# A change to a kernel

A Trainium2 kernel in raw Bass. Each change is traced through the code before it is run; then its result is given, and at the end why.

## The inputs

From the reference program:

~~~python
kernel_name = 'mk_recurrent_d2_jaxref_r8_8e54d6'
~~~

The reference program's inputs, by name, type and shape:

~~~text
L0_attn_x: float32 [4, 512, 128]
L0_attn_w_q: float32 [128, 128]
L0_attn_b_q: float32 [128]
L0_attn_w_k: float32 [128, 128]
L0_attn_b_k: float32 [128]
L0_attn_w_v: float32 [128, 32]
L0_attn_b_v: float32 [32]
L0_attn_rms_q_w: float32 [8]
L0_attn_rms_k_w: float32 [8]
L0_attn_w_o: float32 [128, 128]
L0_attn_b_o: float32 [128]
L0_ffn_gate_w: float32 [128, 8]
L0_ffn_gate_b: float32 [8]
L0_ffn_w1: float32 [8, 128, 512]
L0_ffn_b1: float32 [8, 512]
L0_ffn_w2: float32 [8, 512, 128]
L0_ffn_b2: float32 [8, 128]
L1_attn_ln1_g: float32 [128]
L1_attn_ln1_b: float32 [128]
L1_attn_wq: float32 [128, 128]
L1_attn_bq: float32 [128]
L1_attn_wk: float32 [128, 128]
L1_attn_bk: float32 [128]
L1_attn_wv: float32 [128, 128]
L1_attn_bv: float32 [128]
L1_attn_wproj: float32 [128, 128]
L1_attn_bproj: float32 [128]
L1_attn_ln2_g: float32 [128]
L1_attn_ln2_b: float32 [128]
L1_attn_w1: float32 [128, 512]
L1_attn_b1: float32 [512]
L1_attn_w2: float32 [512, 128]
L1_attn_b2: float32 [128]
L1_ffn_gate_w: float32 [8, 128]
L1_ffn_gate_b: float32 [8]
L1_ffn_expert_bias: float32 [8]
L1_ffn_w1: float32 [8, 128, 512]
L1_ffn_b1: float32 [8, 512]
L1_ffn_w2: float32 [8, 512, 128]
L1_ffn_b2: float32 [8, 128]
~~~

## The kernel

This version passes the check below. Parts that the changes do not touch are left out, as marked.

~~~python
from contextlib import ExitStack
import concourse.bass as bass
import numpy as np
from concourse import mybir
F32 = mybir.dt.float32
BF16 = mybir.dt.bfloat16
ALU = mybir.AluOpType
ACT = mybir.ActivationFunctionType
AX = mybir.AxisListType
P = 128
D = 128
B, T = 4, 512
NT = T // P
NTT = B * NT
H, HD = 16, 8
NU = T // 64
NE, DF = 8, 512
FC = DF // P
WB = 2 * DF + FC + D
NXT = NTT + NE
NG = NXT // 2
# ... lines 22 to 35 left out
    "edges": (("shl", 3 * P), ("edge", 1024)),
}
PERIODS = range(1, 11)
# ... lines 39 to 45 stand in the diff
JOIN_AT = [at(4, 2), at(4, 8), at(5, 4), at(6, 2)]
# ... lines 47 to 53 stand in the diff
    def __call__(self, ins):
        self.n += 1
        ins.then_inc(self.sem, 1)
        self.eng.wait_ge(self.sem, self.n)
    def beside(self, ins):
        self.n += 1
        ins.then_inc(self.sem, 1)
    def meet(self):
        self.eng.wait_ge(self.sem, self.n)
class Bank:
    def __init__(self):
        self.held = None
    def take(self, eng, freed_by, count):
        if self.held is not None:
            eng.wait_ge(*self.held)
        self.held = (freed_by, count)
def flat(t):
    return t[:, :, :].rearrange("p n e -> p (n e)")
def block_kernel(nc, a, out, dbg):
    with ExitStack() as ctx:
# ... lines 74 to 78 left out
        ps_turn = ctx.enter_context(nc.psum_tensor("ps_turn", [P, 2, 512], F32))
        ps_proj = ctx.enter_context(nc.psum_tensor("ps_proj", [P, 2, 512], F32))
        SLOT = [ps_score[:, n, :] for n in range(2)]
        EX, ED, CT, M = ps_turn[:, 0, :], ps_turn[:, 1, :], ps_proj[:, 0, :], ps_proj[:, 1, :]
        blob = {}
        W = {}
        for name, fields in BLOBS.items():
            dt = BF16 if name in ("masks", "edges") else F32
            blob[name] = sb(name, [P, sum(n for _, n in fields)], dt)
            lo = 0
# ... lines 89 to 98 left out
        earlier = W["cnst"][:, 0:P]
# ... lines 100 to 106 left out
        xrT = sb("xrT", [P, B * T])
        q2raw = sb("q2raw", [P, B * T])
        s_out = sb("s_out", [P, NTT * D])
        moe = sb("moe", [P, NTT * D])
        spread = sb("spread", [P, B * T])
        tj = xrT[:, 3 * T:4 * T]
# ... lines 113 to 127 left out
        mstats = sb("mstats", [P, NT, 6])
# ... lines 129 to 204 left out
        hidden = q2raw[:, :].rearrange("p (c n) -> p c n", c=FC)
        x3 = a["x"].rearrange("b (t p) d -> p (b t) d", p=P)
        out3 = out.rearrange("b (t p) d -> p (b t) d", p=P)
# ... lines 208 to 228 left out
        dve_chain = sem("dve_chain")
# ... lines 230 to 243 left out
        j_e = sem("j_tanh")
        j_x = sem("j_joined")
        stored = sem("stored")
# ... lines 247 to 263 left out
        class Experts:
            def __init__(self):
                self.loaded = [sem(f"x_in_ring{n}") for n in range(2)]
                self.turned, self.kept = sem("x_turned"), sem("x_turned_kept")
                self.up, self.biased, self.hidden = sem("x_up"), sem("x_biased"), sem("x_hidden")
                self.down, self.y, self.y_biased = sem("x_down"), sem("x_y"), sem("x_y_biased")
                self.stored = sem("x_stored")
# ... lines 271 to 278 left out
            def store(self, sp, g):
                i = g % NG
                sp.wait_ge(self.y_biased, g + 1)
                sp.dma_start(sorted_y[2 * i * P:2 * (i + 1) * P, :].rearrange("(n p) d -> p n d", p=P),
                             ys[:, 2 * (g % 2):2 * (g % 2) + 2, :]).then_inc(self.stored, 16)
# ... lines 284 to 297 left out
            def pe_down(self, te, g, up_bank):
                te.wait_ge(self.hidden, g + 1)
# ... lines 300 to 310 left out
            def act_hidden(self, ac, g):
                ac.wait_ge(self.biased, 2 * g + 2)
                h_ = hT[:, :, :].rearrange("p n k -> p (n k)")
                nc.scalar.activation(h_, h_, ACT.Gelu if g < NG else ACT.Relu).then_inc(self.hidden, 1)
            def act_out(self, ac, g):
                ac.wait_ge(self.down, g + 1)
                if g >= 2:
                    ac.wait_ge(self.stored, 16 * (g - 1))
                nc.scalar.activation(ys[:, 2 * (g % 2):2 * (g % 2) + 2, :].rearrange("p n k -> p (n k)"),
                                     EX[:, 0:2 * P], ACT.Copy).then_inc(self.y, 1)
            def vec_bias(self, dv, g):
                for n, bank in enumerate((EX, ED)):
                    dv.wait_ge(self.up, 2 * g + n + 1)
                    if n == 0 and g >= 1:
                        dv.wait_ge(self.down, g)
                    nc.vector.tensor_tensor(hT[:, n, :].rearrange("p (c k) -> p c k", c=FC), bank.rearrange("p (c k) -> p c k", c=FC),
                                            b1s[:, 2 * (g % 2) + n, :, None].broadcast_to([P, FC, P]), ALU.add).then_inc(self.biased, 1)
            def pool_bias(self, po, g):
                po.wait_ge(self.y, g + 1)
                po.wait_ge(self.loaded[g % 2], 48 * (g // 2 + 1))
                at_ = slice(2 * (g % 2), 2 * (g % 2) + 2)
                nc.gpsimd.tensor_tensor(ys[:, at_, :], ys[:, at_, :], b2r[:, at_, :], ALU.add).then_inc(self.y_biased, 1)
        ex = Experts()
# ... lines 334 to 366 left out
        class Mlp:
            var, rstd, h = sem("m_var"), sem("m_rstd"), sem("m_h")
            tr, hT, up, act = sem("m_turned"), sem("m_turned_kept"), sem("m_up"), sem("m_hidden")
            b2, dn, out = sem("m_out_bias"), sem("m_down"), sem("m_out")
        f, g1, m1 = First, Second, Mlp
# ... lines 372 to 375 left out
        TILES = (1, 2, 3, 0)
# ... lines 377 to 380 left out
        def halves(m, w):
            lo = 64 * m + 32 * w
            return ((0, lo, 64),) if lo + 64 <= T else ((0, lo, 32), (32, 0, 32))
        def tensor_program(te):
            misc, exb, edb = Bank(), Bank(), Bank()
# ... lines 386 to 419 left out
            def values0(b):
                misc.take(te, f.v, b + 1)
                te.matmul(M[0:64, 0:32], xnT[:, b * T + T - 64:b * T + T], W["L0_wv"], start=True, stop=True)
                te.matmul(M[64:128, 0:32], xnT[:, b * T:b * T + 64], W["L0_wv"], start=True, stop=True)
                for u in range(1, NU):
                    ins = te.matmul(M[:, 32 * u:32 * u + 32], xnT[:, b * T + 64 * u - 64:b * T + 64 * u + 64],
                                    W["L0_wv"], start=True, stop=True)
                ins.then_inc(f.vp, 1)
# ... lines 428 to 474 left out
            def inverse_sum(b):
                te.wait_ge(f.inv, b + 1)
                misc.take(te, f.sinv, b + 1)
                te.matmul(M[:, 0:NT * H], ones[:, :], inv[:, :, :].rearrange("p t h -> p (t h)"), start=True, stop=True).then_inc(f.tot, 1)
            def turn_fitness(b):
                te.wait_ge(f.fit, 2 * b + 2)
                misc.take(te, f.fTs, b + 1)
                te.transpose(M[:, 0:P], fitshift[:, :], ident).then_inc(f.fT, 1)
            def spread_fitness(b):
                te.wait_ge(f.fTs, b + 1)
                misc.take(te, f.q2, b + 1)
                for t in range(NT):
                    ins = te.matmul(M[:, t * P:(t + 1) * P], fsel[:, t, :], fitT[0:64, :], start=True, stop=True)
                ins.then_inc(f.spread, 1)
# ... lines 489 to 542 left out
            def project_out(s, L, b, n):
                te.wait_ge(s.hTs, NT * b + n + 1)
                te.matmul(M[:, P:2 * P], headT[:, :], W[f"L{L}_wo"], start=True, stop=True).then_inc(s.op, 1)
# ... lines 546 to 566 left out
            def values1(b, c):
                misc.take(te, g1.v, 4 * b + 2 * c + 2)
                for m in range(4):
                    lo = b * T + 64 * (4 * c + m)
# ... lines 571 to 603 left out
            def turn_max(b):
                te.wait_ge(g1.mx, NU * (b + 1))
                misc.take(te, g1.shf, b + 1)
                te.transpose(M[:, 0:P], gm[:, b % 2, :], ident).then_inc(g1.shT, 1)
# ... lines 608 to 645 left out
            def mlp_turn(c):
                te.wait_ge(m1.h, NT * (c + 1))
                misc.take(te, m1.hT, c + 1)
                for t in range(NT):
                    ins = te.transpose(M[:, t * P:(t + 1) * P], hx[:, t * D:(t + 1) * D], ident)
                ins.then_inc(m1.tr, 1)
            def mlp_up(c, half):
                place = PLACE["up", 1, c, half]
                te.wait_ge(m1.hT, c + 1)
                slots[place].take(te, m1.act, FC * c + 2 * half + 2)
                for n in range(2):
                    ch = 2 * half + n
                    te.matmul(SLOT[place][:, n * T:(n + 1) * T], W["L1_mw1"][:, ch * P:(ch + 1) * P], hxT[:, :],
                              start=True, stop=True).then_inc(m1.up, 1)
            def mlp_down(c):
                te.wait_ge(m1.act, FC * (c + 1))
                misc.take(te, m1.out, c + 1)
                for t in range(NT):
# ... lines 664 to 670 stand in the diff
            project0(0, 1)
            turn_norm(0, 1)
            square_sums(0)
# ... lines 674 to 684 left out
            for p in PERIODS:
                b0, b1, c = p - 1, p - 5, p - 7
                for k in range(STEPS):
# ... lines 688 to 693 stand in the diff
                            turn_back(f, b0 - 1, u // 2 - 1)
                    if 0 <= b1 - 1 < B and u >= 0:
# ... lines 696 to 701 stand in the diff
                        scores1(b1, k)
                    if k == 0:
                        if 0 <= b0 - 2 < B:
# ... lines 705 to 718 stand in the diff
                        if k == 2:
# ... lines 720 to 734 stand in the diff
                        if s == JOIN_AT[n] + 3:
                            gates(1, n)
                        if s - PROJECT_AT[n] in (0, 1):
# ... lines 738 to 748 stand in the diff
                        if k == 5:
                            mlp_turn(c)
                        if k in (6, 7):
# ... lines 752 to 773 left out
        def scalar_program(ac):
            def keep_turned(L, c):
                n = B * L + c
                ac.wait_ge(n_tr, n + 1)
                nc.scalar.activation((xnT, xrT)[L][:, c * T:(c + 1) * T], ED, ACT.Copy).then_inc(n_xT, 1)
# ... lines 779 to 792 left out
            def tanh(b, n):
# ... lines 794 to 797 left out
                nc.scalar.activation(th[:, n % 2, :], SLOT[PLACE["p1", 0, b, n]], ACT.Tanh, scale=0.5).then_inc(f.th, 1)
            def exp(s, L, b, u):
# ... lines 800 to 803 left out
                elif L == 1:
                    ac.wait_ge(f.pv, NU * B)
# ... lines 806 to 822 left out
            def keep_in1(b, z):
# ... lines 824 to 829 left out
                nc.scalar.activation((q32, k32)[z][:, :], M, ACT.Identity, bias=fold[:, z:z + 1],
                                     scale=(float(HD) ** -0.5, 1.0)[z]).then_inc((g1.qe, g1.ke)[z], 1)
            def keep_values1(b, c):
                ac.wait_ge(g1.vp, 2 * b + c + 1)
                if c == 0:
                    if b < 2:
                        ac.wait_ge(g1.clear, b + 1)
                    else:
                        ac.wait_ge(g1.pv, NU * (b - 1))
                for w in range(2):
                    r = slice(64 * w, 64 * w + 64)
                    nc.scalar.activation(v[r, b % 2, 4 * c:4 * c + 4, :].rearrange("p m (h e) -> p m h e", e=18)[:, :, :, 9 * w:9 * w + 8],
# ... lines 842 to 856 stand in the diff
                    nc.scalar.activation(hidden[:, ch, :], SLOT[PLACE["up", 1, c, half]][:, n * T:(n + 1) * T], ACT.Gelu,
                                         bias=fold[:, 4 + ch:5 + ch]).then_inc(m1.act, 1)
            keep_turned(0, 0)
# ... lines 860 to 863 left out
            keep_turned(0, 2)
            keep_turned(0, 3)
            for p in PERIODS:
# ... lines 867 to 872 stand in the diff
                        exp(f, 0, b0 - 1, u)
                    if 0 <= b1 - 1 < B and u >= 0:
                        exp(g1, 1, b1 - 1, u)
                    if 0 <= b0 < B and k < NU:
# ... lines 877 to 882 left out
                    for n in range(B):
                        if s == JOIN_AT[n]:
                            join_tanh(0, n)
                        if s == JOIN_AT[n] + 2:
                            keep_turned(1, n)
                        if s - PROJECT_AT[n] in (0, 1):
                            keep_in1(n, s - PROJECT_AT[n])
# ... lines 890 to 901 left out
                    if 0 <= b1 - 1 < B:
                        if u in (5, 7):
# ... lines 904 to 919 stand in the diff
                        if 0 <= b1 - 1 < B:
                            keep_context(g1, b1 - 1, NT - 1)
        def vector_program(dv):
            st = Steps(dv, dve_chain)
            def norm_stats(L, c):
                if L == 0:
                    dv.wait_ge(x_in[c], 16)
                for t in range(c * NT, (c + 1) * NT):
                    st.beside(nc.vector.bn_stats(stats[:, t, :], x[:, t * D:(t + 1) * D]))
                st.meet()
                for t in range(c * NT, (c + 1) * NT):
                    st.beside(nc.vector.bn_aggr(mv[:, t, :], stats[:, t, :]))
                st.meet()
                v_ = mv[:, c * NT:(c + 1) * NT, 1]
                if L == 0:
                    nc.vector.tensor_scalar(var[:, c, 0, :], v_, LN_EPS, None, ALU.add).then_inc(n_var, 1)
                else:
# ... lines 937 to 939 left out
                    nc.vector.tensor_scalar(var[:, c, 1, :], lnt[:, :], LN_EPS, None, ALU.add).then_inc(n_var, 1)
            def normalise_x(L, c):
                dv.wait_ge(n_rstd, B * L + c + 1)
                if L == 1:
# ... lines 944 to 948 left out
                    for t in range(NT):
                        i = c * NT + t
                        nc.vector.tensor_scalar(xraw[:, t * D:(t + 1) * D], x[:, i * D:(i + 1) * D], mv[:, i, 0:1],
                                                rboth[:, c, t:t + 1], ALU.subtract, ALU.mult).then_inc(n_xr, 1)
                for t in range(NT):
                    i = c * NT + t
                    nc.vector.tensor_scalar(xn[:, i * D:(i + 1) * D], x[:, i * D:(i + 1) * D], mv[:, i, 0:1],
                                            rstd[:, c, 0, t:t + 1], ALU.subtract, ALU.mult).then_inc(n_xn, 1)
# ... lines 957 to 966 left out
            def keep_gates(L):
                dv.wait_ge(n_gp, B * (L + 1))
                bank = (CT, EX)[L][:, 0:P].rearrange("p (t e) -> p t e", e=NE)
                if L == 0:
                    dv.wait_ge(in_["second"], 16)
                    nc.vector.tensor_tensor(gate[:, :, :], bank, W["L0_gb"][:, None, :].broadcast_to([P, NTT, NE]), ALU.add).then_inc(n_gate, 1)
                    dv.wait_ge(n_gate, 1)
                else:
                    nc.vector.tensor_tensor(gate[:, :, :], bank, unscale[:, :, None].broadcast_to([P, NTT, NE]), ALU.mult).then_inc(n_gate, 1)
# ... lines 976 to 993 left out
            def tile_experts(L):
# ... lines 995 to 1003 left out
                st.beside(nc.vector.memset(first8[:, 0:1], 0.0))
                st(nc.vector.tensor_copy(first8[:, 1:NE], tiles8[:, 0:NE - 1]))
                got = running(first8, last8, NE, lambda t_, lo, hi: t_[:, lo:hi])
                st(nc.vector.tensor_tensor(count8[:, :], got[:, :], tiles8[:, :], ALU.add))
                st(nc.vector.tensor_tensor(reached[:, :, :], tile_no[:, :, None].broadcast_to([P, NXT, NE]),
                                           count8[:, None, :].broadcast_to([P, NXT, NE]), ALU.is_ge))
                st(nc.vector.tensor_reduce(expertf[:, :], reached[:, :, :], AX.X, ALU.add))
                nc.vector.tensor_scalar(expert[:, :], expertf[:, :], float(NE - 1), None, ALU.min).then_inc(r_exp, 1)
                return got
            def positions(first):
                st(nc.vector.tensor_scalar(tiles8[:, :], first[:, :], float(P), None, ALU.mult))
                st(nc.vector.tensor_tensor(before_tile[:, :, :], before_tile[:, :, :], tiles8[:, None, :].broadcast_to([P, NTT, NE]), ALU.add))
                st(nc.vector.tensor_tensor(before_tile[:, :, :], before_tile[:, :, :],
                                           ED[:, 0:P].rearrange("p (t e) -> p t e", e=NE), ALU.add))
                st(nc.vector.tensor_tensor(before_tile[:, :, :], before_tile[:, :, :], pick8b[:, :, :], ALU.mult))
# ... lines 1019 to 1037 stand in the diff
                    dv.wait_ge(f.rk, b)
                nc.vector.tensor_scalar(mean, M[:, 0:P], 1.0 / HD, RMS_EPS, ALU.mult, ALU.add).then_inc(f.mean, 1)
            def rms_inverse(b):
                dv.wait_ge(f.root, b + 1)
                st(nc.vector.reciprocal(root, root))
                st(nc.vector.tensor_tensor(rtmp, root, root, ALU.mult))
                st(nc.vector.tensor_tensor(rtmp, rtmp, mean, ALU.mult))
                st(nc.vector.tensor_scalar(rtmp, rtmp, -0.5, 1.5, ALU.mult, ALU.add))
                nc.vector.tensor_tensor(root, root, rtmp, ALU.mult).then_inc(f.rr, 1)
            def normalise(b, z):
                dv.wait_ge((f.rq, f.rk)[z], b + 1)
                full = (qn[b % 2], k32[:, :])[z]
                nc.vector.scalar_tensor_tensor(out=full, in0=(q32, k32)[z][:, :], scalar=rms[:, z:z + 1], in1=M,
                                               op0=ALU.mult, op1=ALU.mult).then_inc((f.qn, f.kn)[z], 1)
                dv.wait_ge((f.qn, f.kn)[z], b + 1)
                if b >= 1:
                    dv.wait_ge(*(q_packed0, k_packed0)[z](b - 1))
                split(dv, st, (qh, kh)[z], full, (f.qpart, f.kpart)[z], 3 * b)
            def reduce0(b, n):
                t, hf = n // 2, n % 2
                dv.wait_ge(f.th, NU * b + n + 1)
                nc.vector.tensor_reduce(gmx[b % 2][:, t, :].rearrange("p (a r) -> p a r", a=2)[:, :, 4 * hf:4 * hf + 4],
                                        SLOT[PLACE["p1", 0, b, n]].rearrange("p (a j k) -> p a j k", a=2, k=P),
                                        AX.X, ALU.max).then_inc(f.mx, 1)
                nc.vector.tensor_reduce(tsum[:, t, :].rearrange("p (a r) -> p a r", a=2)[:, :, 4 * hf:4 * hf + 4],
                                        th[:, n % 2, :].rearrange("p (a j k) -> p a j k", a=2, k=P),
                                        AX.X, ALU.add).then_inc(f.sum, 1)
            def keep_values0(b):
                dv.wait_ge(f.vp, b + 1)
                if b == 0:
                    dv.wait_ge(v0_made, 4)
                if b >= 2:
                    dv.wait_ge(f.pv, NU * (b - 1))
                nc.vector.tensor_tensor(v0[b % 2].rearrange("p u (g e) -> p u g e", e=32)[:, :, :, 0:8],
                                        M[:, 0:256].rearrange("p (u g e) -> p u g e", g=4, e=8),
                                        W["L0_bv"].rearrange("p (g e) -> p g e", e=8)[:, None, :, :].broadcast_to([P, NU, 4, 8]),
                                        ALU.add).then_inc(f.v, 1)
            def inverse(b):
                dv.wait_ge(f.sum, NU * b + NU)
                st(nc.vector.tensor_tensor(inv[:, :, :], tsum[:, :, :], tab_nm[:, :, None].broadcast_to([P, NT, H]), ALU.add))
                st(nc.vector.tensor_scalar(inv[:, :, :], inv[:, :, :], 1.0 / (2 * T), 1.0, ALU.mult, ALU.add))
                nc.vector.reciprocal(inv[:, :, :], inv[:, :, :]).then_inc(f.inv, 1)
            def fitness(b):
                dv.wait_ge(f.tot, b + 1)
                nc.vector.tensor_reduce(sinv[:, :], M[:, 0:NT * H].rearrange("p (t h) -> p h t", h=H), AX.X, ALU.add).then_inc(f.sinv, 1)
                dv.wait_ge(f.sinv, b + 1)
                st(nc.vector.reciprocal(sinv[:, :], sinv[:, :]))
                f_ = fitshift[:, 0:64].rearrange("p (h t) -> p t h", t=NT)
                nc.vector.tensor_tensor(f_, inv[:, :, :], sinv[:, None, :].broadcast_to([P, NT, H]), ALU.mult).then_inc(f.fit, 1)
                dv.wait_ge(f.fit, 2 * b + 1)
                nc.vector.scalar_tensor_tensor(out=fitshift[:, 64:128].rearrange("p (h t) -> p t h", t=NT), in0=gmx[b % 2], scalar=-1.0,
                                               in1=f_, op0=ALU.mult, op1=ALU.mult).then_inc(f.fit, 1)
            def turned_fitness(b):
                dv.wait_ge(f.fT, b + 1)
                nc.vector.tensor_copy(fitT[:, :], M[:, 0:P]).then_inc(f.fTs, 1)
                if b >= 1:
                    dv.wait_ge(f.q2ld, 288 * b)
                dv.wait_ge(f.fTs, b + 1)
                split(dv, st, sh3[64:128], fitT[64:128, :], f.shpart, 3 * b)
            def fit_q(b):
                dv.wait_ge(f.spread, b + 1)
                if b == 0:
                    dv.wait_ge(r_sorted, 16 * NTT)
                nc.vector.tensor_tensor(q2f[:, :], qn[b % 2], M, ALU.mult).then_inc(f.q2, 1)
                dv.wait_ge(f.q2, b + 1)
                split(dv, st, parts2, q2f[:, :], f.q2part, 3 * b)
            def normalise_head(b, t):
# ... lines 1105 to 1110 left out
                nc.vector.tensor_tensor(head[:, :].rearrange("p (g j e) -> p j g e", g=4, e=8), o[:, :, :, 0:8],
                                        wtot[:, :].rearrange("p (j g) -> p j g", g=4)[:, :, :, None].broadcast_to([P, 4, 4, 8]),
                                        ALU.mult).then_inc(f.hd, 1)
            def keep_out0(b, t):
                n = NT * b + t
                dv.wait_ge(f.op, n + 1)
                nc.vector.tensor_tensor(s_out[:, n * D:(n + 1) * D], M[:, P:2 * P], W["L0_bo"], ALU.add).then_inc(f.o, 1)
            def keep_folded():
# ... lines 1119 to 1124 left out
                nc.vector.tensor_scalar(fold[:, 0:1], fold[:, 0:1], float(HD) ** -0.5, None, ALU.mult).then_inc(g1.folded, 1)
            def keep_out_bias():
                dv.wait_ge(g1.fold, 2)
                nc.vector.tensor_tensor(bout[:, :], M[:, 0:D], W["L1_bo"], ALU.add).then_inc(g1.bo, 1)
                dv.wait_ge(g1.bo, 1)
                nc.vector.tensor_copy(fold[:, 3:4], fold[:, 2:3]).then_inc(g1.folded, 1)
            def split_in(b, z):
                dv.wait_ge((g1.qe, g1.ke)[z], b + 1)
                if b >= 1:
                    dv.wait_ge((g1.qld, g1.kld)[z], 192 * b)
                else:
                    dv.wait_ge(*(q_packed0, k_packed0)[z](B - 1))
                split(dv, st, (qh, kh)[z], (q32, k32)[z][:, :], (g1.qpart, g1.kpart)[z], 3 * b)
            def reduce1(b, m):
                dv.wait_ge(g1.sc1, NU * b + m + 1)
                nc.vector.tensor_reduce(gm[:, b % 2, :].rearrange("p (a m r) -> p a m r", a=2, m=NU)[:, :, m, :],
                                        SLOT[PLACE["p1", 1, b, m]].rearrange("p (a r k) -> p a r k", a=2, k=64),
                                        AX.X, ALU.max).then_inc(g1.mx, 1)
            def shift_parts(b):
                dv.wait_ge(g1.shT, b + 1)
                nc.vector.tensor_scalar(shf[:, :], M[:, 0:P], -1.0, None, ALU.mult).then_inc(g1.shf, 1)
                if b >= 1:
                    dv.wait_ge(g1.shst, 16 * b)
                else:
                    dv.wait_ge(f.q2ld, 288 * B)
                dv.wait_ge(g1.shf, b + 1)
                split(dv, st, sh3, shf[:, :], g1.shpart, 3 * b)
            def blend(b, t):
# ... lines 1153 to 1157 left out
                st(nc.vector.tensor_tensor(w_, w_, tab_w[:, t, None, :].broadcast_to([P, H, 2]), ALU.mult))
                if b >= 1 and t == 0:
                    dv.wait_ge(g1.ht, NT * b)
                nc.vector.tensor_tensor(blended[:, t, :, :].rearrange("p a (h e) -> p h a e", e=HD), o[:, :, :, 0:8],
                                        w_[:, :, :, None].broadcast_to([P, H, 2, 8]), ALU.mult).then_inc(g1.bl, 1)
            def keep_out1(b, n):
                dv.wait_ge(g1.op, NT * b + n + 1)
                if n == 0:
# ... lines 1166 to 1177 stand in the diff
                nc.vector.tensor_scalar(mvar[:, :], mmv[:, :, 1], LN_EPS, None, ALU.add).then_inc(m1.var, 1)
            def mlp_norm(c):
                dv.wait_ge(m1.rstd, c + 1)
                if c >= 1:
                    dv.wait_ge(m1.tr, c)
                for t in range(NT):
                    i = c * NT + t
# ... lines 1185 to 1191 stand in the diff
            norm_stats(0, 0)
            norm_stats(0, 1)
            normalise_x(0, 0)
# ... lines 1195 to 1197 left out
            st.beside(nc.vector.tensor_scalar(rms[:, 0:1], W["L0_rms"][:, 0:1], float(1 / np.sqrt(np.float32(HD))), None, ALU.mult))
# ... lines 1199 to 1201 left out
            mean_square(0)
            normalise_x(0, 3)
            rms_inverse(0)
            normalise(0, 0)
            normalise(0, 1)
# ... lines 1207 to 1210 left out
            positions(got)
            keep_out_bias()
            for p in PERIODS:
# ... lines 1214 to 1231 stand in the diff
                        keep_out0(b0 - 2, 2 + k)
                    if 0 <= b1 - 1 < B and u == 6:
# ... lines 1234 to 1267 stand in the diff
                    if s == ROUTE_AT + 1:
                        got = tile_experts(1)
                    if s == ROUTE_AT + 2:
                        positions(got)
                    if 0 <= c < B:
                        if k == 3:
# ... lines 1274 to 1285 stand in the diff
                if L == 0:
                    nc.gpsimd.tensor_tensor(rstd[:, c, 0, :], var[:, c, 0, :], neghalf[:, 0:NT], ALU.pow).then_inc(n_rstd, 1)
                else:
                    nc.gpsimd.tensor_tensor(rstd[:, c, :, :].rearrange("p a t -> p (a t)"), var[:, c, :, :].rearrange("p a t -> p (a t)"),
                                            neghalf[:, :], ALU.pow).then_inc(n_rstd, 1)
            def scatter(L):
                po.wait_ge(n_xn, NTT * (L + 1))
                po.wait_ge(r_pos, L + 1)
                for t in range(NTT):
                    po.indirect_dma_start(out=sorted_x, out_offset=bass.IndirectOffsetOnAxis(ap=pos[:, t:t + 1], axis=0),
                                          in_=xn[:, t * D:(t + 1) * D], in_offset=None).then_inc(r_sorted, 16)
            def gather(L):
                po.wait_ge(ex.stored, 16 * NG * (L + 1))
                for t in range(NTT):
                    po.indirect_dma_start(out=moe[:, t * D:(t + 1) * D], out_offset=None, in_=sorted_y,
                                          in_offset=bass.IndirectOffsetOnAxis(ap=pos[:, t:t + 1], axis=0)).then_inc(back[t // NT], 16)
            def residual(c):
                po.wait_ge(g1.bo, 1)
                po.wait_ge(j_x, c + 1)
                po.wait_ge(n_xn, NTT + NT * (c + 1))
                s4 = s_out[:, c * T:(c + 1) * T].rearrange("p (t d) -> p t d", d=D)
                x4 = xn[:, c * T:(c + 1) * T].rearrange("p (t d) -> p t d", d=D)
                nc.gpsimd.tensor_tensor(s4, x4, bout[:, None, :].broadcast_to([P, NT, D]), ALU.add).then_inc(g1.res, 1)
            def clear_values(z):
                if z == 0:
                    po.wait_ge(f.sc2, NU * 3)
                else:
                    po.wait_ge(f.pv, NU * B)
                po.memset(v[:, z, :, :], 0.0).then_inc(v_clear, 1)
                po.wait_ge(v_clear, 3 * z + 1)
# ... lines 1316 to 1318 left out
                po.wait_ge(v_clear, 3 * z + 3)
                po.sem_inc(g1.clear, 1)
            def mlp_root(c):
                po.wait_ge(m1.var, c + 1)
                nc.gpsimd.tensor_tensor(mrstd[:, :], mvar[:, :], neghalf[:, 0:NT], ALU.pow).then_inc(m1.rstd, 1)
            def mlp_bias(c):
                po.wait_ge(m1.h, NT * (c + 1))
                s4 = s_out[:, c * T:(c + 1) * T].rearrange("p (t d) -> p t d", d=D)
                nc.gpsimd.tensor_tensor(s4, s4, W["L1_mb2"][:, None, :].broadcast_to([P, NT, D]), ALU.add).then_inc(m1.b2, 1)
            po.memset(neghalf[:, :], -0.5).then_inc(made, 1)
            po.memset(ones[:, :], 1.0).then_inc(made, 1)
            po.memset(moe[:, 0:NXT // 2 * D], 0.0).then_inc(made, 1)
            for n in range(2):
                po.memset(v0[n], 0.0).then_inc(v0_made, 1)
            po.wait_ge(v0_made, 2)
            for n in range(2):
                po.memset(v0[n].rearrange("p u (g e) -> p u g e", e=32)[:, :, :, 8], 1.0).then_inc(v0_made, 1)
            po.wait_ge(made, 3)
            for c in range(B):
                root_norm(0, c)
            for h in range(2):
                po.dma_start(sorted_x[h * (NXT // 2) * P:(h + 1) * (NXT // 2) * P, :].rearrange("(n p) d -> p n d", p=P),
                             moe[:, 0:NXT // 2 * D].rearrange("p (n d) -> p n d", d=D)).then_inc(filled, 16)
            pack(po, K0[0], kh, K_TERMS, f.kpart, 0, f.kld0)
            po.wait_ge(filled, 32)
            scatter(0)
            po.wait_ge(g1.folded, 1)
            ln = W["L1_ln"]
            for w_, z in ((W["L1_wqk"], 0), (W["L1_wv"], 0), (W["L1_mw1"], 2)):
                nc.gpsimd.tensor_scalar(w_, w_, ln[:, z:z + 1], None, ALU.mult).then_inc(g1.scaled, 1)
            for p in PERIODS:
# ... lines 1350 to 1358 stand in the diff
                        residual(JOIN[s])
                    if s == at(5, 0):
                        clear_values(0)
                    if s == at(6, 0):
# ... lines 1363 to 1373 stand in the diff
                sp.dma_start(blob[name][:, :], src).then_inc(in_[name], 16)
            def load_x(b):
                sp.dma_start(x[:, b * T:(b + 1) * T].rearrange("p (n d) -> p n d", d=D), x3[:, b * NT:(b + 1) * NT, :]).then_inc(x_in[b], 16)
            def pack0(b, z):
                if b >= 1:
                    sp.wait_ge(*(q_packed0, k_packed0)[z](b - 1))
                if z == 0 and b >= 2:
                    sp.wait_ge(f.sc1, NU * (b - 1))
                if z == 1 and b >= 3:
                    sp.wait_ge(f.sc2, NU * (b - 2))
                pack(sp, (Q0, K0)[z][b], (qh, kh)[z], (Q_TERMS, K_TERMS)[z],
                     (f.qpart, f.kpart)[z], 3 * b, (f.qld, f.kld)[z])
            def pack_fit(b):
                if b >= 1:
                    sp.wait_ge(f.q2ld, 288 * b)
                    sp.wait_ge(f.sc2, NU * b)
# ... lines 1390 to 1403 left out
            def pack_shift(b):
                if b >= 1:
                    sp.wait_ge(g1.shld, 32 * b)
                    sp.wait_ge(g1.sc2, NU * b)
# ... lines 1408 to 1428 left out
            for p in PERIODS:
                b0, b1, c = p - 1, p - 5, p - 7
                for k in range(STEPS):
# ... lines 1432 to 1439 left out
                    if s in FIRST_LOADS:
# ... lines 1441 to 1443 left out
                        ex.load(sp, NG * L)
                        ex.load(sp, NG * L + 1)
                    if s - 2 in GROUP:
                        g = GROUP[s - 2]
                        ex.store(sp, g)
                        if g % NG + 2 < NG:
                            ex.load(sp, g + 2)
                    if 1 <= b0 + 1 < B and k in (6, 7):
                        pack0(b0 + 1, k - 6)
                    if 0 <= b0 < B and k == 10:
# ... lines 1454 to 1465 stand in the diff
            sync_program(sp)
        @block.vector
# ... lines 1468 to 1473 left out
        def _(po):
            gpsimd_program(po)
# ... lines 1476 to 1538 left out
    for L, q, k, v, o in ((0, "w_q", "w_k", "w_v", "w_o"), (1, "wq", "wk", "wv", "wproj")):
# ... lines 1540 to 1573 left out
~~~

## The check

Each version is built for the chip and then run in the instruction-level simulator with its race detector on. The run must end, and the outputs must be finite and agree with the reference within bounds. A version can fail by a data race, a semaphore race, a deadlock, NaN or inf, wrong values, a read of memory that it has not written, or a refusal by the build. The simulator fills memory that was never written with NaN and refuses most reads of bytes that still belong to an earlier tile.

## Change 1, to the kernel above

~~~diff
--- before.py
+++ after.py
@@ -39,7 +39,7 @@
 STEPS = 11
 def at(p, k):
     return STEPS * p + k
-GROUP_AT = [at(1, 6), at(1, 8), at(1, 10), at(2, 1), at(2, 3), at(2, 5), at(2, 7), at(2, 9), at(3, 0), at(3, 2), at(3, 4), at(3, 6),
+GROUP_AT = [at(1, 5), at(1, 7), at(1, 9), at(2, 0), at(2, 2), at(2, 4), at(2, 6), at(2, 8), at(2, 10), at(3, 1), at(3, 3), at(3, 5),
             at(7, 2), at(7, 4), at(7, 6), at(7, 8), at(7, 10), at(8, 1), at(8, 3), at(8, 5), at(8, 7), at(8, 9), at(9, 0), at(9, 2)]
 GROUP = {s: g for g, s in enumerate(GROUP_AT)}
 FIRST_LOADS = {at(1, 2): 0, at(7, 0): 1}
@@ -47,7 +47,6 @@
 JOIN = {s: c for c, s in enumerate(JOIN_AT)}
 PROJECT_AT = [at(4, 5), at(5, 1), at(6, 0), at(7, 0)]
 ROUTE_AT = at(6, 6)
-LAST_JOIN = {at(10, 0): 0, at(10, 1): 1, at(10, 2): 2, at(10, 10): 3}
 class Steps:
     def __init__(self, eng, sem):
         self.eng, self.sem, self.n = eng, sem, 0
@@ -664,7 +663,8 @@
                     for ch in range(FC):
                         ins = te.matmul(M[:, t * D:(t + 1) * D], hidden[:, ch, t * P:(t + 1) * P],
                                         W["L1_mw2"][:, ch * D:(ch + 1) * D], start=(ch == 0), stop=(ch == FC - 1))
-                ins.then_inc(m1.dn, 1)
+                    if t % 2 == 1:
+                        ins.then_inc(m1.dn, 1)
             te.wait_ge(in_["first"], 16)
             turn_norm(0, 0)
             project0(0, 0)
@@ -688,6 +688,13 @@
                     s, u = at(p, k), k - 3
                     if s in GROUP:
                         ex.pe_turn(te, GROUP[s], edb)
+                    if 0 <= b0 < B:
+                        if k == 8:
+                            inverse_sum(b0)
+                        if k == 10:
+                            spread_fitness(b0)
+                    if 0 <= b1 < B and k == 8:
+                        turn_max(b1)
                     if 0 <= b0 - 1 < B and u >= 0:
                         logits0(b0 - 1, u)
                         if u in (3, 5, 7):
@@ -696,6 +703,16 @@
                         logits1(b1 - 1, u)
                         if u in (3, 5, 7):
                             turn_back(g1, b1 - 1, u // 2 - 1)
+                    if 0 <= b0 - 1 < B and u in (4, 6):
+                        project_out(f, 0, b0 - 1, u // 2 - 2)
+                    if 0 <= b0 - 2 < B and k < 2:
+                        project_out(f, 0, b0 - 2, 2 + k)
+                    if 0 <= b1 - 1 < B and u == 6:
+                        project_out(g1, 1, b1 - 1, 0)
+                    if 0 <= b1 - 2 < B and k < 3:
+                        project_out(g1, 1, b1 - 2, 1 + k)
+                    if 0 <= b0 < B and k == 9:
+                        turn_fitness(b0)
                     if 0 <= b0 < B and k < NU:
                         scores0(b0, k)
                     if 0 <= b1 < B and k < NU:
@@ -705,14 +722,6 @@
                             turn_back(f, b0 - 2, 3)
                         if 0 <= b1 - 2 < B:
                             turn_back(g1, b1 - 2, 3)
-                    if 0 <= b0 - 1 < B and u in (4, 6):
-                        project_out(f, 0, b0 - 1, u // 2 - 2)
-                    if 0 <= b0 - 2 < B and k < 2:
-                        project_out(f, 0, b0 - 2, 2 + k)
-                    if 0 <= b1 - 1 < B and u == 6:
-                        project_out(g1, 1, b1 - 1, 0)
-                    if 0 <= b1 - 2 < B and k < 3:
-                        project_out(g1, 1, b1 - 2, 1 + k)
                     if 1 <= b0 + 1 < B:
                         if k < 2:
                             project0(b0 + 1, k)
@@ -720,15 +729,8 @@
                             square_sums(b0 + 1)
                         if k in (4, 5):
                             spread_rms(b0 + 1, k - 4)
-                    if 0 <= b0 < B:
-                        if k == 2:
-                            values0(b0)
-                        if k == 8:
-                            inverse_sum(b0)
-                        if k == 9:
-                            turn_fitness(b0)
-                        if k == 10:
-                            spread_fitness(b0)
+                    if 0 <= b0 < B and k == 3:
+                        values0(b0)
                     for n in range(B):
                         if s == JOIN_AT[n] + 2:
                             turn_norm(1, n)
@@ -738,11 +740,8 @@
                             project1(n, s - PROJECT_AT[n])
                     if s == ROUTE_AT + 1:
                         count_routes(1)
-                    if 0 <= b1 < B:
-                        if k in (2, 4):
-                            values1(b1, k // 2 - 1)
-                        if k == 8:
-                            turn_max(b1)
+                    if 0 <= b1 < B and k in (2, 4):
+                        values1(b1, k // 2 - 1)
                     if s in GROUP:
                         ex.pe_up(te, GROUP[s], exb, edb)
                     if 0 <= c < B:
@@ -842,15 +841,15 @@
                                          M[r, :].rearrange("p (m h e) -> p m h e", m=4, e=HD), ACT.Copy).then_inc(g1.v, 1)
             def join_tanh(L, c):
                 ac.wait_ge(back[c], 16 * NT * (L + 1))
-                if L + c > 0:
-                    ac.wait_ge(j_x, B * L + c)
-                nc.scalar.activation(tj, moe[:, c * T:(c + 1) * T], ACT.Tanh, scale=(1.0, 0.5)[L]).then_inc(j_e, 1)
+                if c > 0 or L == 1:
+                    ac.wait_ge(j_x, c if L == 0 else B)
+                nc.scalar.activation(tj if L == 0 else xrT[:, c * T:(c + 1) * T], moe[:, c * T:(c + 1) * T], ACT.Tanh, scale=(1.0, 0.5)[L]).then_inc(j_e, 1)
             def mlp_keep_turned(c):
                 ac.wait_ge(m1.tr, c + 1)
                 nc.scalar.activation(hxT[:, :], M, ACT.Copy).then_inc(m1.hT, 1)
             def mlp_hidden(c, half):
                 if c >= 1 and half == 0:
-                    ac.wait_ge(m1.dn, c)
+                    ac.wait_ge(m1.dn, 2 * c)
                 for n in range(2):
                     ch = 2 * half + n
                     ac.wait_ge(m1.up, FC * c + ch + 1)
@@ -867,6 +866,8 @@
                 b0, b1, c = p - 1, p - 5, p - 7
                 for k in range(STEPS):
                     s, u = at(p, k), k - 3
+                    if s - 2 in GROUP:
+                        ex.act_out(ac, GROUP[s - 2])
                     if s in GROUP:
                         ex.act_turn(ac, GROUP[s])
                     if 0 <= b0 - 1 < B and u >= 0:
@@ -904,16 +905,15 @@
                             keep_head(g1, b1 - 1, u // 2 - 2)
                         if u in (2, 4, 6):
                             keep_context(g1, b1 - 1, u // 2 - 1)
-                    if s in GROUP:
-                        ex.act_hidden(ac, GROUP[s])
                     if 0 <= b0 - 2 < B and k == 0:
                         keep_head(f, b0 - 2, 3)
                     if 0 <= b1 - 2 < B and k in (0, 1):
                         keep_head(g1, b1 - 2, 2 + k)
                     if s - 1 in GROUP:
-                        ex.act_out(ac, GROUP[s - 1])
-                    if s in LAST_JOIN:
-                        join_tanh(1, LAST_JOIN[s])
+                        ex.act_hidden(ac, GROUP[s - 1])
+                    if s == at(10, 0):
+                        for n in range(B):
+                            join_tanh(1, n)
                     if k == STEPS - 1:
                         if 0 <= b0 - 1 < B:
                             keep_context(f, b0 - 1, NT - 1)
@@ -1019,19 +1019,30 @@
                 st(nc.vector.tensor_reduce(posf[:, :], before_tile[:, :, :], AX.X, ALU.add))
                 nc.vector.tensor_copy(pos[:, :], posf[:, :]).then_inc(r_pos, 1)
             def join(L, c):
-                y, s_, x_ = (z[:, c * T:(c + 1) * T] for z in (moe, s_out, x))
+                y, s_, x_, t_ = (z[:, c * T:(c + 1) * T] for z in (moe, s_out, x, xrT))
                 dv.wait_ge(j_e, B * L + c + 1)
                 if L == 0:
                     dv.wait_ge(f.o, NT * (c + 1))
-                else:
-                    dv.wait_ge(m1.out, c + 1)
-                st(nc.vector.scalar_tensor_tensor(out=y, in0=tj, scalar=1.0, in1=y, op0=ALU.add, op1=ALU.mult))
-                st(nc.vector.tensor_tensor(y, y, s_, ALU.mult))
-                if L == 0:
+                    st(nc.vector.scalar_tensor_tensor(out=y, in0=tj, scalar=1.0, in1=y, op0=ALU.add, op1=ALU.mult))
+                    st(nc.vector.tensor_tensor(y, y, s_, ALU.mult))
                     nc.vector.tensor_tensor(x_, x_, y, ALU.add).then_inc(j_x, 1)
                 else:
-                    nc.vector.scalar_tensor_tensor(out=x_, in0=y, scalar=0.5, in1=x_, op0=ALU.mult, op1=ALU.add).then_inc(j_x, 1)
+                    dv.wait_ge(*((m1.out, c + 1) if c < B - 1 else (m1.b2, B)))
+                    st(nc.vector.scalar_tensor_tensor(out=y, in0=t_, scalar=1.0, in1=y, op0=ALU.add, op1=ALU.mult))
+                    st(nc.vector.tensor_tensor(s_, y, s_, ALU.mult))
+                    ins = nc.vector.scalar_tensor_tensor(out=x_, in0=s_, scalar=0.5, in1=x_, op0=ALU.mult, op1=ALU.add)
+                    if c == B - 1:
+                        st(ins)
+                        return
+                    ins.then_inc(j_x, 1)
                 dv.wait_ge(j_x, B * L + c + 1)
+            def last_out():
+                for h in range(2):
+                    lo = (B - 1) * T + h * 2 * D
+                    dv.wait_ge(m1.dn, 2 * B - 1 + h)
+                    st(nc.vector.scalar_tensor_tensor(out=s_out[:, lo:lo + 2 * D], in0=M[:, h * 2 * D:(h + 1) * 2 * D], scalar=0.5,
+                                                      in1=moe[:, lo:lo + 2 * D], op0=ALU.mult, op1=ALU.mult))
+                    nc.vector.tensor_tensor(x[:, lo:lo + 2 * D], x[:, lo:lo + 2 * D], s_out[:, lo:lo + 2 * D], ALU.add).then_inc(j_x, 1)
             def mean_square(b):
                 dv.wait_ge(f.ss, b + 1)
                 if b >= 1:
@@ -1166,12 +1177,9 @@
                     dv.wait_ge(g1.res, b + 1)
                 i = NT * b + TILES[n]
                 nc.vector.tensor_tensor(s_out[:, i * D:(i + 1) * D], s_out[:, i * D:(i + 1) * D], M[:, P:2 * P], ALU.add).then_inc(g1.o, 1)
+                dv.wait_ge(g1.o, NT * b + n + 1)
+                st(nc.vector.bn_stats(mstats[:, TILES[n], :], s_out[:, i * D:(i + 1) * D]))
             def mlp_stats(c):
-                dv.wait_ge(g1.o, NT * (c + 1))
-                for t in range(NT):
-                    i = c * NT + t
-                    st.beside(nc.vector.bn_stats(mstats[:, t, :], s_out[:, i * D:(i + 1) * D]))
-                st.meet()
                 for t in range(NT):
                     st.beside(nc.vector.bn_aggr(mmv[:, t, :], mstats[:, t, :]))
                 st.meet()
@@ -1185,7 +1193,7 @@
                     nc.vector.tensor_scalar(hx[:, t * D:(t + 1) * D], s_out[:, i * D:(i + 1) * D], mmv[:, t, 0:1],
                                             mrstd[:, t:t + 1], ALU.subtract, ALU.mult).then_inc(m1.h, 1)
             def mlp_out(c):
-                dv.wait_ge(m1.dn, c + 1)
+                dv.wait_ge(m1.dn, 2 * c + 2)
                 dv.wait_ge(m1.b2, c + 1)
                 nc.vector.tensor_tensor(s_out[:, c * T:(c + 1) * T], s_out[:, c * T:(c + 1) * T], M, ALU.add).then_inc(m1.out, 1)
             dv.wait_ge(made, 3)
@@ -1214,18 +1222,33 @@
                 b0, b1, c = p - 1, p - 5, p - 7
                 for k in range(STEPS):
                     s, u = at(p, k), k - 3
+                    if s - 1 in GROUP:
+                        ex.vec_bias(dv, GROUP[s - 1])
+                    if 1 <= b0 + 1 < B:
+                        if k == 3:
+                            mean_square(b0 + 1)
+                        if k == 4:
+                            rms_inverse(b0 + 1)
+                        if k in (5, 6):
+                            normalise(b0 + 1, k - 5)
+                    if 0 <= b0 < B and k == 4:
+                        keep_values0(b0)
+                    for n in range(B):
+                        if s - PROJECT_AT[n] in (1, 2):
+                            split_in(n, s - PROJECT_AT[n] - 1)
+                    if 0 <= c < B - 1 and k == 10:
+                        mlp_out(c)
+                    if 0 <= b0 < B:
+                        if k == 8:
+                            fitness(b0)
+                        if k == 10:
+                            fit_q(b0)
+                    if 0 <= b1 < B and k == 8:
+                        shift_parts(b1)
                     if 0 <= b0 - 1 < B and u in (3, 5, 7):
                         normalise_head(b0 - 1, u // 2 - 1)
-                    if 0 <= b0 - 2 < B and k == 0:
-                        normalise_head(b0 - 2, 3)
                     if 0 <= b1 - 1 < B and u in (3, 5, 7):
                         blend(b1 - 1, u // 2 - 1)
-                    if 0 <= b1 - 2 < B and k == 0:
-                        blend(b1 - 2, 3)
-                    if 0 <= b0 < B and k < NU:
-                        reduce0(b0, k)
-                    if 0 <= b1 < B and k < NU:
-                        reduce1(b1, k)
                     if 0 <= b0 - 1 < B and u in (4, 6):
                         keep_out0(b0 - 1, u // 2 - 2)
                     if 0 <= b0 - 2 < B and k < 2:
@@ -1234,34 +1257,24 @@
                         keep_out1(b1 - 1, 0)
                     if 0 <= b1 - 2 < B and k < 3:
                         keep_out1(b1 - 2, 1 + k)
-                    if 1 <= b0 + 1 < B:
-                        if k == 2:
-                            mean_square(b0 + 1)
-                        if k == 3:
-                            rms_inverse(b0 + 1)
-                        if k in (4, 5):
-                            normalise(b0 + 1, k - 4)
-                    if 0 <= b0 < B:
-                        if k == 2:
-                            keep_values0(b0)
-                        if k == 7:
-                            inverse(b0)
-                        if k == 8:
-                            fitness(b0)
-                        if k == 9:
-                            turned_fitness(b0)
-                        if k == 10:
-                            fit_q(b0)
-                    if 0 <= b1 < B and k == 8:
-                        shift_parts(b1)
+                    if 0 <= b0 < B and k == 9:
+                        turned_fitness(b0)
+                    if 0 <= b0 - 2 < B and k == 0:
+                        normalise_head(b0 - 2, 3)
+                    if 0 <= b1 - 2 < B and k == 0:
+                        blend(b1 - 2, 3)
+                    if 0 <= b0 < B and k < NU:
+                        reduce0(b0, k)
+                    if 0 <= b1 < B and k < NU:
+                        reduce1(b1, k)
+                    if 0 <= b0 < B and k == 7:
+                        inverse(b0)
                     for n in range(B):
                         if s == JOIN_AT[n]:
                             join(0, n)
                             norm_stats(1, n)
                         if s == JOIN_AT[n] + 1:
                             normalise_x(1, n)
-                        if s - PROJECT_AT[n] in (1, 2):
-                            split_in(n, s - PROJECT_AT[n] - 1)
                     if s == ROUTE_AT:
                         keep_gates(1)
                         pick_expert(1)
@@ -1274,12 +1287,10 @@
                             mlp_stats(c)
                         if k == 4:
                             mlp_norm(c)
-                        if k == 9:
-                            mlp_out(c)
-                    if s in GROUP:
-                        ex.vec_bias(dv, GROUP[s])
-                    if s in LAST_JOIN:
-                        join(1, LAST_JOIN[s])
+                    if s == at(10, 4):
+                        for n in range(B):
+                            join(1, n)
+                        last_out()
         def gpsimd_program(po):
             def root_norm(L, c):
                 po.wait_ge(n_var, B * L + c + 1)
@@ -1350,9 +1361,12 @@
                 c = p - 7
                 for k in range(STEPS):
                     s = at(p, k)
-                    if s - 1 in GROUP:
-                        ex.pool_bias(po, GROUP[s - 1])
-                    if s - 1 == GROUP_AT[NG - 1]:
+                    if 0 <= c < B and k == 3:
+                        mlp_root(c)
+                        mlp_bias(c)
+                    if s - 2 in GROUP:
+                        ex.pool_bias(po, GROUP[s - 2])
+                    if s - 2 == GROUP_AT[NG - 1]:
                         gather(0)
                     if s in JOIN:
                         root_norm(1, JOIN[s])
@@ -1363,11 +1377,8 @@
                         clear_values(1)
                     if s == ROUTE_AT + 2:
                         scatter(1)
-                    if s - 1 == GROUP_AT[2 * NG - 1]:
+                    if s - 2 == GROUP_AT[2 * NG - 1]:
                         gather(1)
-                    if 0 <= c < B and k == 3:
-                        mlp_root(c)
-                        mlp_bias(c)
         def sync_program(sp):
             def load_blob(name):
                 src = a[name].bitcast(BF16) if name in ("masks", "edges") else a[name]
@@ -1454,12 +1465,15 @@
                         pack_fit(b0)
                     if 0 <= b1 < B and k == 10:
                         pack_shift(b1)
-                    if s in LAST_JOIN:
-                        n = LAST_JOIN[s]
-                        sp.wait_ge(j_x, B + n + 1)
-                        sp.dma_start(out3[:, n * NT:(n + 1) * NT, :],
-                                     x[:, n * T:(n + 1) * T].rearrange("p (n d) -> p n d", d=D)).then_inc(stored, 16)
-            sp.wait_ge(stored, 16 * B)
+            for n in range(B - 1):
+                sp.wait_ge(j_x, B + n + 1)
+                sp.dma_start(out3[:, n * NT:(n + 1) * NT, :],
+                             x[:, n * T:(n + 1) * T].rearrange("p (n d) -> p n d", d=D)).then_inc(stored, 16)
+            for h in range(2):
+                lo = (B - 1) * NT + 2 * h
+                sp.wait_ge(j_x, 2 * B + h)
+                sp.dma_start(out3[:, lo:lo + 2, :], x[:, lo * D:(lo + 2) * D].rearrange("p (n d) -> p n d", d=D)).then_inc(stored, 16)
+            sp.wait_ge(stored, 16 * (B + 1))
             sp.wait_ge(ex.stored, 32 * NG)
         @block.sync
         def _(sp):
~~~

### Trace

1. The diff, in order.
- GROUP_AT: layer-0 groups move one step earlier. LAST_JOIN goes.
- mlp_down: `m1.dn` is incremented after t=1 and after t=3, so twice per c. Bank M.
- tensor_program: `inverse_sum`, `spread_fitness` and `turn_max` go to the front of a step. `project_out` moves up, `turn_fitness` follows it, and `values0` goes from k=2 to k=3. All use M.
- scalar_program: `join_tanh` for L=1 writes xrT per batch, all at (10,0). `mlp_hidden` waits `2 * c`. `act_out` goes to s+2 and `act_hidden` to s+1.
- vector_program: `join` is rewritten and `last_out` added. `keep_out1` takes over `bn_stats`. `mlp_out` moves to k=10 for c<3. The loop is reordered and `vec_bias` goes to s+1.
- gpsimd_program: mlp work goes first; `pool_bias` and `gather` go to s+2.
- sync_program: output stores follow the loop, the last one in halves.

2. Group steps. NXT = 16+8 = 24 and NG = 12. The first twelve entries are 16, 18, 20, 22, ..., 34, 36, 38, two apart; the last twelve run 79 to 101, also two apart. `store` already tests `s - 2`, which matches `pool_bias` at s+2. For g=5, `act_out` waits `stored` >= 64, which is stores 0 to 3, so its ys slot is free. `load(g+2)` follows `store(g)`, which waits `y_biased`, so b1s and b2r are released. The call site of `pe_down` is left out, so its position in a step is not checked; the counted wait `te.wait_ge(self.hidden, g + 1)` protects its data.

3. Does the new M order cross between TensorE and VectorE? In a period with b0+1 valid, TensorE takes square sums at k=2, values0 at k=3 and spreads at k=4,5. VectorE takes mean_square at k=3, then rms_inverse and keep_values0 at k=4, then normalise at k=5,6. The orders agree. At k=8 inverse_sum waits `f.inv`, produced at the end of VectorE's k=7; fitness then opens k=8. At k=9 project_out precedes turn_fitness, while VectorE runs keep_out0 and then turned_fitness. At k=10 spread_fitness and fit_q lead. The printed lines show no cycle. Where the head transpose takes M is left out.

4. Can GpSimd stall the loop at k=3? For p=8, `mlp_bias(1)` waits for `m1.h` from VectorE step (8,4), and `pool_bias` for the group at (8,1) now sits behind it. VectorE at (8,4) first does vec_bias for group (8,3). That group's load was issued by SP at (8,1), after the store of group (7,10), so no chain returns to the blocked pool_bias. The mlp_norm wait on `m1.rstd` is met because `mlp_root` precedes `mlp_bias`.

5. Statistics. `keep_out1` waits `g1.o >= NT*b+n+1` before reading its own s_out slice. For c, tile n=0 is written at k=9 of the prior period and n=1..3 at k=0..2; mlp_stats runs at k=3. The next write to mstats is at k=9, after that read. The removed wait for all of `g1.o` is covered by the four waits in keep_out1, and `st` completes each bn_stats.

6. Does tanh overwrite live xrT? At (10,0) ScalarE has passed keep_in1 and keep_values1, whose waits follow the TensorE projections. VectorE's layer-0 reads of tj are covered by `j_x >= B`. `join(1,c)` reads after `j_e >= 4+c+1`. Any alias of xrT in the left-out declarations cannot be judged.

7. Counts at the end. Layer 0 leaves j_x = 4 and batches 0..2 make 5, 6, 7. Batch 3 uses `st(ins)` and returns, and last_out makes 8 and 9. SP waits 5, 6, 7, then 8 and 9, and `stored` totals 5*16 = `16 * (B + 1)`. m1.dn per c goes 2, 4, 6, then 7 and 8; `mlp_hidden` waits 2c, `mlp_out` 2c+2 and `last_out` 7 and 8. Nothing printed waits for m1.out to reach 4 except a later take of M, and no later printed take occurs.

8. Arithmetic. For c=3, y = (t+1)·moe and x gains 0.5·y·s, where s already holds the second bias through `m1.b2 >= B`. last_out adds 0.5·M·y. The sum equals the old form. At (10,4) mlp_norm(3) precedes join, so `m1.b2` can arrive. TensorE's (10,5) to (10,9) work needs nothing that VectorE does later.

9. Are last_out's operands legal? `scalar_tensor_tensor` has one PSUM input, M, and one SBUF input, with an fp32 SBUF output. That is allowed.

10. What orders VectorE's first read of M against TensorE? M is `ps_proj[:, 1, :]`, 512 fp32 = 2 KiB, one bank. `mlp_down(3)` writes columns 0..255 (t=0,1) and the t=1 matmul raises dn to 7. TensorE continues at once with t=2 and t=3, eight matmuls into columns 256..511 on the same 128 partitions, with no intervening wait printed. VectorE sits at `dv.wait_ge(m1.dn, 2 * B - 1 + h)` with 7 for h=0, and then reads `M[:, 0:256]`. Bytes are disjoint, but the Trainium skill's PSUM page says a TensorE write and a VectorE read in one bank and quadrant collide even at disjoint columns, and that guarding must be by bank and quadrant. The old `mlp_out` waited for all four tiles. `mlp_out` for c<3 still waits 2c+2, so only the last batch is exposed.

11. Does a line close it? The second wait, 8, comes after the first read. `misc.take` orders only the next owner of M. The h=0 read and the t=2,3 writes remain unordered.

12. Weighing. Queue order, counts and values hold in the printed lines. The fault found is the h=0 read of M beside the t=2,3 writes, met at the tail and on nearly every schedule, since VectorE arrives early. The doubt is whether the detector works by bank or by bytes, and whether left-out CT reads already share a bank in flight. The likelier outcome is a race report on bank M.

Verdict before the run: it fails with a data race (chance of passing: 45 in 100).

### Result

The version failed with a data race.

~~~text
PsumBankConflict: PSUM bank conflict (core 0): DVE READ(ps_proj) and the earlier PE WRITE(ps_proj) both use PSUM bank 7, partitions 0-31, and nothing orders them: the earlier instruction is PE instruction #5472 and engine DVE is only synchronized with PE instructions through #5464.
Prior Instruction I-10156 :  PE Matmult out=[dt.float32@ps_proj_set+896:[[1024, 128], [1, 128]]] in=[dt.float32@third_set+1560:[[1827, 128], [1, 128]], dt.float32@q2raw_set+1920:[[2048, 128], [1, 128]]] start_tensor_calc=False stop_tensor_calc=True tile_size=(128, 128) tile_position=(0, 0)  update:S[m_down]++1
Current Instruction I-2758 : DVE TensorScalarPtr wait:S[m_down]>=7 out=[dt.float32@s_out_set+1536:[[2048, 128], [1, 256]]] in=[dt.float32@ps_proj_set+512:[[1024, 128], [1, 256]], 0.5, dt.float32@moe_set+1536:[[2048, 128], [1, 256]]] op0=AluOpType.mult reverse0=False op1=AluOpType.mult reverse1=False apply_transpose=False is_tensor_scalar_addr=False is_scalar_tensor_tensor=True is_tensor_tensor_scan=False negate_second_output=False  update:S[dve_chain]++1
~~~

## Trying a fix

Step 10 found this. DVE's wait for `m_down` >= 7 covers PE only through #5464, the last t=1 matmul; #5472, the last t=3 matmul at `ps_proj`+896, shares bank 7. The repair must make both halves' reads wait for 8, `2 * B`.

~~~diff
--- before.py
+++ after.py
@@ -1040,5 +1040,5 @@
                 for h in range(2):
                     lo = (B - 1) * T + h * 2 * D
-                    dv.wait_ge(m1.dn, 2 * B - 1 + h)
+                    dv.wait_ge(m1.dn, 2 * B)
                     st(nc.vector.scalar_tensor_tensor(out=s_out[:, lo:lo + 2 * D], in0=M[:, h * 2 * D:(h + 1) * 2 * D], scalar=0.5,
                                                       in1=moe[:, lo:lo + 2 * D], op0=ALU.mult, op1=ALU.mult))
~~~

The eighth `m1.dn` increment sits on the final t=3 matmul, so both reads of M in `last_out` come after every write to that bank. TensorE needs nothing from `last_out`, so the later wait closes no cycle. The counts 8 and 9 of `j_x` and the half stores stay as they are. The remaining risk is a fault in the final two halves or stores, which the stopped run had not reached; their operands and counts agree. Chance of passing: 93 in 100.

The patched version passed the check.

The pass confirms that a wait for 8 before both reads leaves no unordered access to the bank; the patched version was not run on a chip. It is a cure, at the cost of the overlap between the first half's read and the t=2,3 matmuls. The statement above that the repair "must make both halves' reads wait for 8" is too strong: t=2,3 could instead write another free bank. The half stores remain.

## Why change 1 failed

The deciding rule is bank exclusion, not byte overlap. It comes from the Trainium skill's PSUM page and is the rule the message applies. Before the change `m1.dn` rose only after t=3, so its one wait covered all writes to `M`.

A chip would be exposed too: that page reports `PSUM_COLLISION` and wrong read data when the two accesses overlap in time. This kernel on a chip: not run.

The trace in hindsight. The verdict before the run was right. Steps 10 and 11 decided it, and both hold. The counts recompute: groups at 16 to 38 and 79 to 101, `m1.dn` at 7 and 8, `j_x` at 8 and 9.

The result settles step 12's doubt whether the detector works by bank: it does. "VectorE arrives early" was a guess, and the message needs no timing, only missing order. Steps 2, 3 and 6 rested partly on left-out lines (the `pe_down` call site, the head transpose's bank, aliases of `xrT`). The failing run neither confirms nor refutes them singly; the patched version passed with those parts unchanged, so the check found no fault there.

To carry over. When a matmul group's completion increment is split so that a reader starts on the first half, check that the matmuls still to come write another PSUM bank (or quadrant); disjoint columns of the same bank do not make the early read safe.
